# A change to a kernel

A Trainium2 kernel in raw Bass for eight cores. Each change is traced through the code before it is run; then its result is given, and at the end why.

## The inputs

From the reference program:

~~~python
kernel_name = 'mk_conv_preact_d2_conv_nchw256_b1e158'
_drawn_inputs = setup_inputs
def setup_inputs(seed: int = 0):
    np.random.seed(seed)
    _w = jnp.asarray
    def _rec_inputs():
        import jax
        import jax.numpy as jnp
        _gk = jax.random.key(seed)
        x = -0.000125 + 0.9999 * jax.random.normal(jax.random.fold_in(_gk, 1), (8, 256, 128, 128), jnp.float32)
        return x
    x = _rec_inputs()
    def _L0_conv_setup():
        import jax, jax.numpy as jnp
        import numpy as np
        HEADS = 4
        DIM_HEAD = 32
        EPS = 1e-05
        key = jax.random.key(seed)
        ks = jax.random.split(key, 4)
        B, dim, H, W = (8, 256, 128, 128)
        hidden = HEADS * DIM_HEAD
        x = jax.random.normal(ks[0], (B, dim, H, W), dtype=jnp.float32)
        qkv_w = jax.random.normal(ks[1], (3 * hidden, dim), dtype=jnp.float32) * (1.0 / np.sqrt(dim))
        conv_w = jax.random.normal(ks[2], (dim, hidden), dtype=jnp.float32) * (1.0 / np.sqrt(hidden))
        conv_b = jax.random.normal(ks[3], (dim,), dtype=jnp.float32) * 0.01
        gamma = jnp.ones((dim,), dtype=jnp.float32)
        beta = jnp.zeros((dim,), dtype=jnp.float32)
        return {'x': x, 'qkv_w': qkv_w, 'conv_w': conv_w, 'conv_b': conv_b, 'gamma': gamma, 'beta': beta}
    _L0_conv_all = _L0_conv_setup()
    _L0_conv_in = {k: v for k, v in _L0_conv_all.items() if k in ('qkv_w', 'conv_w', 'conv_b', 'gamma', 'beta', )}
    del _L0_conv_all
    def _L1_conv_setup():
        import jax, jax.numpy as jnp
        import numpy as np
        key = jax.random.key(seed)
        k1, k2, k3, k4 = jax.random.split(key, 4)
        B, C, O, H, W = (32, 256, 256, 56, 56)
        HID = max(C // 16, 8)
        x = jax.random.normal(k1, (B, C, H, W), dtype=jnp.float32)
        w_conv = jax.random.normal(k2, (O, C, 1, 1), dtype=jnp.float32) / np.sqrt(C)
        w_se1 = jax.random.normal(k3, (HID, C), dtype=jnp.float32) / np.sqrt(C)
        w_se_out = jax.random.normal(k4, (O * C, HID), dtype=jnp.float32) / np.sqrt(HID)
        return {'x': x, 'w_conv': w_conv, 'w_se1': w_se1, 'w_se_out': w_se_out}
    _L1_conv_all = _L1_conv_setup()
    _L1_conv_in = {k: v for k, v in _L1_conv_all.items() if k in ('w_conv', 'w_se1', 'w_se_out', )}
    del _L1_conv_all
    return {
        "x": x,
        "L0_conv_qkv_w": _L0_conv_in["qkv_w"],
        "L0_conv_conv_w": _L0_conv_in["conv_w"],
        "L0_conv_conv_b": _L0_conv_in["conv_b"],
        "L0_conv_gamma": _L0_conv_in["gamma"],
        "L0_conv_beta": _L0_conv_in["beta"],
        "L1_conv_w_conv": _L1_conv_in["w_conv"],
        "L1_conv_w_se1": _L1_conv_in["w_se1"],
        "L1_conv_w_se_out": _L1_conv_in["w_se_out"],
    }
def setup_inputs(seed=0):
    import zlib
    import numpy as np
    out = dict(_drawn_inputs(seed))
    spreads = {'L0_conv_gamma': (1.0, 0.6), 'L0_conv_beta': (0.0, 0.1)}
    factors = {'L0_conv_qkv_w': 8.0, 'L0_conv_conv_w': 8.0, 'L0_conv_conv_b': 8.0}
    for name, (base, spread) in spreads.items():
        noise = np.random.default_rng([zlib.crc32(name.encode()), seed]).standard_normal(out[name].shape)
        drawn = base * np.exp(spread * noise) if base else spread * noise
        out[name] = jnp.asarray(drawn.astype(out[name].dtype))
    for name, factor in factors.items():
        out[name] = (out[name] * factor).astype(out[name].dtype)
    return out
~~~

## The kernel

This version passes the check below. Parts that the changes do not touch are left out, as marked.

~~~python
import concourse.bass as bass
from concourse import mybir
from contextlib import ExitStack
F32 = mybir.dt.float32
F32R = mybir.dt.float32r
BF16 = mybir.dt.bfloat16
ALU = mybir.AluOpType
ACT = mybir.ActivationFunctionType
AXX = mybir.AxisListType.X
P = 128
HEADS, DH = 4, 32
HID = HEADS * DH
GC = 8
T = 512
NT = T // P
EPS = 1e-5
BIG = 3.0e38
PARTS = ((0, 0), (0, 1), (1, 0))
def block_program(nc, x, x_tok, qkv_t, conv_t, vecs_in, w1_t, se1_t, se_w, out):
    NCH = x.shape[0]
    NH = x.shape[2]
    N = NCH * T
    C = NH * P
    J = se1_t.shape[2]
    S1C = C + 2
    JS = P // J
    PAIRS = NCH // 2
    pieces = [(c, 2) for c in range(0, NCH - 8, 2)] + [(c, 1) for c in range(NCH - 8, NCH - 1)]
    q_dram = nc.dram_tensor("q_dram", (NCH, P, T), F32, kind="Internal").ap()
    se_dram = nc.dram_tensor("se_dram", (P, J // 2, C), F32, kind="Internal").ap()
    ctx = ExitStack()
    with ctx:
        def sb(name, shape, dtype=F32):
            return ctx.enter_context(nc.sbuf_tensor(name, shape, dtype))
        def sem(name):
            return ctx.enter_context(nc.semaphore(name))
        x_sb = sb("x_sb", [P, NCH, NH, T])
# ... lines 38 to 40 left out
        group = sb("group", [P, P])
        headmask = sb("headmask", [P, P])
        powers = sb("powers", [P, NH])
        wide = sb("wide", [P, NH * 3 * HID + NH * P])
        wT = wide[:, 0:NH * 3 * HID].rearrange("p (h o) -> p h o", h=NH)
        sT = wide[:, NH * 3 * HID:].rearrange("p (h c) -> p h c", h=NH)
        WB = wT[:, :, 0:C]
        wqk = sb("wqk", [P, 2, NH, 2 * HID], F32R)
        MThl = wqk[:, :, :, :].rearrange("p s h o -> p (s h o)")[:, 0:2 * C].rearrange("p (s c) -> p s c", s=2)
        convT = sb("convT", [P, C])
# ... lines 51 to 53 left out
        work = sb("work", [P, 8 * T])
# ... lines 55 to 61 left out
        WS = e_hl[:, :, :, :].rearrange("p t s c -> p (t s c)").rearrange("p (s h o) -> p s h o", s=2, h=NH)
# ... lines 63 to 77 left out
        MT = sb("MT", [P, C])
# ... lines 79 to 84 left out
        MOST = NCH - 10
        SIDE = [MOST + 2 * n for n in range(3)]
        side_mean, side_sq, side_dev, side_dd, side_d = (ctxm[:, n * len(SIDE):(n + 1) * len(SIDE)] for n in range(5))
        side_shift = ctxm[:, 32:34]
        MORE = MOST / (NCH - MOST)
        sm = sb("sm", [P, 22, NH])
        (DEV, SVAR, RR, NB, DELTA, D2, VB, RS, A, TT, CC, SQS, AD, MEAN1, VAR1, DEV1, S1, R1,
         VEC, DD, NM, MR) = (sm[:, n, :] for n in range(22))
        DEVS, D2S, VS = (sm[:, n:n + 2, :] for n in (0, 4, 6))
        pz = bn[:, :, :, :].rearrange("p h c s -> p (h c s)")[:, 0:C]
        spread = pz[:, :].rearrange("p (h c) -> p h c", h=NH)
        bn_rest = bn[:, :, :, :].rearrange("p h c s -> p (h c s)")[:, C:]
        qs = bn_rest[:, 0:NCH]
        qinv = bn_rest[:, NCH:NCH + 2 * NT * HEADS].rearrange("p (u a) -> p u a", u=2)
        DV, NADSQ, ADSQ, DEVSQ, MEANX = NM, SVAR, D2, DEV, VAR1
        hid = convT[:, 0:4]
        sq_cols = [convT[:, 4 + NH * n:4 + NH * (n + 1)] for n in range(PAIRS)]
        se1R = gram[:, :].rearrange("p (h m) -> p h m", h=NH)
        weights = sT[:, 1, :]
        xt_flat = xt_hl[:, :, :].rearrange("p t c -> p (t c)")
        pair_slots = [xhl[:, 0, :, :, :],
                      xt_flat[:, 0:4 * T].rearrange("p (c s n) -> p c s n", c=2, s=2),
                      qhl[:, :, :].rearrange("p c (s n) -> p c s n", s=2)]
        q_pairs = [pair_slots[n % 3] for n in range(PAIRS)]
        raw_slots = [work[:, 2 * w * T:2 * (w + 1) * T].rearrange("p (c n) -> p c n", c=2) for w in (3, 0, 1)]
        raw_slots = [xt[:, 0, :].rearrange("p (c n) -> p c n", c=2), raw_slots[0],
                     xt[:, 1, :].rearrange("p (c n) -> p c n", c=2)] + raw_slots[1:]
        raw_slot = [n % 5 for n in range(PAIRS)]
        raw_use = [raw_slot[:n + 1].count(raw_slot[n]) for n in range(PAIRS)]
        q_raw = [raw_slots[raw_slot[n]] for n in range(PAIRS)]
        scratch = work[:, 4 * T:6 * T].bitcast(BF16).rearrange("p (c n) -> p c n", c=4)
        scratch_last = [wide[:, h * T:(h + 1) * T].bitcast(BF16).rearrange("p (c n) -> p c n", c=2) for h in range(NH)]
        se_0 = work[:, :].rearrange("p (j o) -> p j o", j=J)
        se_1 = [xhl[:, 1, :, :, :].rearrange("p s h n -> p (s h n)").bitcast(F32).rearrange("p (j o) -> p j o", j=J // 2),
                xt[:, :, :].rearrange("p u c -> p (u c)").rearrange("p (j o) -> p j o", j=J // 2)]
        def se_sb(h, j):
            return se_0[:, j, :] if h == 0 else se_1[j // (J // 2)][:, j % (J // 2), :]
        x1_first = xt_flat[:, 0:4 * T].rearrange("p (s h n) -> p s h n", s=2, h=NH)
        PS = ctx.enter_context(nc.psum_tensor("PS", [P, 8, T], F32))
        ps_k = [PS[:, 0, :], PS[:, 7, :]]
        ps_qc, ps_qt, ps_eT, ps_qT = PS[:, 1, :], PS[:, 2, :], PS[:, 3, :], PS[:, 4, :]
        ps_S, ps_gram = PS[:, 5, 0:S1C], PS[:, 6, 0:2 * HID]
        mix_ring = [PS[:, 2 * n:2 * n + 2, :] for n in range(4)]
        ring = [PS[:, n, :] for n in (4, 5, 6, 7)]
        ps_sT, ps_ctx = [PS[:, 3, 0:P], PS[:, 2, 0:P]], PS[:, 3, C:C + P]
        ps_mt, ps_gm = PS[:, 5, 0:C], PS[:, 3, 0:C]
        ps_wb = [PS[:, 2, 0:C], PS[:, 3, 0:C]]
        ps_gmean1, ps_dev1, ps_hid, ps_const = PS[:, 0, 0:NH], PS[:, 0, 8:8 + NH], PS[:, 0, 16:17], PS[:, 0, 24:24 + NH]
        ps_gvar1 = PS[:, 1, 0:NH]
        ps_gmean, ps_gvar = (PS[:, 4, n:n + NH] for n in (0, 8))
        ps_ymean, ps_yvar = PS[:, 4, 64:64 + NH], PS[:, 6, 2 * HID:2 * HID + NH]
        ps_ctxm = PS[:, 7, 0:P]
        ps_qbias, ps_vbias = PS[:, 4, 0:1], PS[:, 0, P:2 * P]
        x_in = [sem(f"x_in{n}") for n in range(len(pieces))]
        x_last = [sem(f"x_last{h}") for h in range(NH)]
        wqk_in, wc_in, w1_in, se1_in, vec_in = (sem(n) for n in ("wqk_in", "wc_in", "w1_in", "se1_in", "vec_in"))
        se_bounced, se_in = sem("se_bounced"), [sem(f"se_in{h}") for h in range(NH)]
        pool_step, consts = sem("pool_step"), sem("consts")
        shift_seen, shift_ready, side_sums, side_ready = (sem(n) for n in ("shift_seen", "shift_ready", "side_sums", "side_ready"))
        xmost_ready, xstat_ready, xmean_ps, xvar_ready, xgvar_ps = (sem(n) for n in ("xmost_ready", "xstat_ready", "xmean_ps", "xvar_ready", "xgvar_ps"))
# ... lines 145 to 155 left out
        q_st = [sem(f"q_st{u}") for u in range(2)]
        sT_ps, sT_act, sT_dve, ctx_ps, ctxm_ready, mt_ps = (
            sem(n) for n in ("sT_ps", "sT_act", "sT_dve", "ctx_ps", "ctxm_ready", "mt_ps"))
        mth_ready, mtl_ready, mt_ready = (sem(n) for n in ("mth_ready", "mtl_ready", "mt_ready"))
        gram_ready, mu_ready, gm_ps, ymean_ps, pz_ready, yvar_ps, yvar_ready, a_ready = (
            sem(n) for n in ("gram_ready", "mu_ready", "gm_ps", "ymean_ps", "pz_ready", "yvar_ps", "yvar_ready", "a_ready"))
        q_in = [sem(f"q_in{n}") for n in range(5)]
        mixh_act, mixh_pool, mixl_ready = (sem(n) for n in ("mixh_act", "mixh_pool", "mixl_ready"))
        ring_full, ring_used, sq_done = sem("ring_full"), sem("ring_used"), sem("sq_done")
        mean1_ready, gmean1_ps, var1_ready, gvar1_ps, gvar1_ready, dev1_ready, vec1_ready = (
            sem(n) for n in ("mean1_ready", "gmean1_ps", "var1_ready", "gvar1_ps", "gvar1_ready", "dev1_ready", "vec1_ready"))
        se1r_ready, hidden_ps, hidden_exp, weights_ready = (sem(n) for n in ("se1r_ready", "hidden_ps", "hidden_exp", "weights_ready"))
        wb_ps, wb_ready, wsh_ready, ws_ready, const_ps = (
            sem(n) for n in ("wb_ps", "wb_ready", "wsh_ready", "ws_ready", "const_ps"))
        x1f_ready, x1h_ready, x1l_pool, x1l_dve, x1_used = (sem(n) for n in ("x1f_ready", "x1h_ready", "x1l_pool", "x1l_dve", "x1_used"))
        stored = sem("stored")
        SE_PIECES = 4
        SE_IN = [16 * 4, 16 * 3]
        MIXED = NH * PAIRS
        LOWS = PAIRS + 1
        WIDE = 5
        SQUARES = PAIRS - WIDE
        block = ctx.enter_context(nc.Block())
        def mix_high_ready(engine, n):
            engine.wait_ge(q_in[raw_slot[n]], 16 * raw_use[n])
            if n >= 3:
                engine.wait_ge(ring_full, NH * (n - 2))
            elif n == 0:
                engine.wait_ge(qc_ps, NCH - 1)
            elif n == 1:
                engine.wait_ge(S_ps, NCH)
            else:
                engine.wait_ge(gram_ps, NCH)
        @block.sync
        def _(sp):
            for n, (c, size) in enumerate(pieces):
                sp.dma_start(x_sb[:, c:c + size, :, :].rearrange("p c h n -> p c (h n)"),
                             x[c:c + size].rearrange("c p h n -> p c (h n)")).then_inc(x_in[n], 16)
                if n == 1:
                    sp.dma_start(wT[:, :, :], qkv_t).then_inc(wqk_in, 16)
            for h in range(NH):
                sp.dma_start(x_sb[:, NCH - 1, h, :], x[NCH - 1, :, h, :]).then_inc(x_last[h], 16)
            def load_tokens(g):
                u = g % 2
                if g >= 2:
                    sp.wait_ge(xtl_ready, g - 1)
                sp.dma_start(xt_v[:, u, :, :], x_tok[g]).then_inc(xt_in[u], 16)
            def spill(g):
                sp.wait_ge(qT_sb, g + 1)
                sp.dma_start(q_dram[g], qT[:, g % 2, :]).then_inc(q_st[g % 2], 16)
            def load_queries(n):
                if n >= 5:
                    sp.wait_ge(mixl_ready, n - 4 + LOWS - PAIRS)
                sp.dma_start(q_raw[n], q_dram[2 * n:2 * n + 2].rearrange("c p n -> p c n"))\
                  .then_inc(q_in[raw_slot[n]], 16)
            def load_se(h, k):
                js = slice(k * (J // SE_PIECES), (k + 1) * (J // SE_PIECES))
                dst = se_0 if h == 0 else xt[:, :, :].rearrange("p u c -> p (u c)").rearrange("p (j o) -> p j o", j=J // 2)
                off = 0 if h == 0 else J // 2
                sp.dma_start(dst[:, js.start - off:js.stop - off, :], se_w[h][:, js, :]).then_inc(se_in[h], 16)
            for h in range(NH):
                sp.wait_ge(x_last[h], 16)
            for g in range(2):
                load_tokens(g)
            sp.dma_start(convT[:, :], conv_t).then_inc(wc_in, 16)
            sp.dma_start(vecs[:, :, :], vecs_in).then_inc(vec_in, 16)
            sp.dma_start(w1T[:, :, :], w1_t).then_inc(w1_in, 16)
# ... lines 223 to 229 left out
            for u in range(2):
                sp.wait_ge(q_st[u], 16 * (NCH // 2 - 2))
            sp.wait_ge(xtl_ready, NCH - 1)
            load_queries(0)
# ... lines 234 to 243 left out
            spill(NCH - 1)
            for u in range(2):
                sp.wait_ge(q_st[u], 16 * (NCH // 2))
            sp.wait_ge(se_bounced, 16)
            sp.wait_ge(qc_ps, NCH)
            for n in range(5, PAIRS):
                load_queries(n)
                if n == 8:
                    sp.dma_start(se_1[0], se_dram).then_inc(se_in[1], 16)
            for low_of, h, k in ((11, 0, 3), (12, 1, 3), (13, 0, 0), (14, 0, 1), (15, 1, 2)):
                sp.wait_ge(mixl_ready, low_of + 1 + LOWS - PAIRS)
                load_se(h, k)
            sp.wait_ge(sq_done, NH * WIDE)
            load_se(0, 2)
            for n in range(NCH):
                if n < NCH - 1:
                    sp.wait_ge(ring_used, MIXED + NH * (n + 1))
                    sp.dma_start(out[n], x_sb[:, n, :, :]).then_inc(stored, 16)
                else:
                    for h in range(NH):
                        sp.wait_ge(ring_used, MIXED + NH * n + h + 1)
                        sp.dma_start(out[n, :, h, :], x_sb[:, n, h, :]).then_inc(stored, 16)
            sp.wait_ge(stored, 16 * (NCH - 1 + NH))
        @block.gpsimd
        def _(pool):
            gp = nc.gpsimd
            steps = [0]
            def step(ins):
                steps[0] += 1
                ins.then_inc(pool_step, 1)
                pool.wait_ge(pool_step, steps[0])
            step(gp.memset(ident[:, :], 0.0))
# ... lines 276 to 295 left out
            pool.sem_inc(shift_ready, 1)
            pool.wait_ge(side_sums, len(SIDE))
            step(gp.tensor_tensor(side_dev, side_mean, bn[:, 1, 0, 1:2].to_broadcast([P, len(SIDE)]), ALU.subtract))
            step(gp.tensor_tensor(side_dd, side_dev, side_dev, ALU.mult))
# ... lines 300 to 306 left out
            def low_tokens(g):
                pool.wait_ge(xth_ready, g + 1)
                gp.tensor_tensor(xt_hl[:, :, S1C:S1C + C], xt_v[:, g % 2, :, :], xt_hl[:, :, 0:C].bitcast(F32),
                                 ALU.subtract).then_inc(xtl_ready, 1)
            low_tokens(0)
            for g in range(NCH):
# ... lines 313 to 320 left out
                gp.tensor_tensor(qhl_tok[:, u, :, 1, :], q_tok[:, u, :, :], qhl_tok[:, u, :, 0, :].bitcast(F32),
                                 ALU.subtract).then_inc(ql_ready, 1)
            def mix_high(n):
                mix_high_ready(pool, n)
                gp.tensor_copy(q_pairs[n][:, :, 0, :], q_raw[n]).then_inc(mixh_pool, 1)
# ... lines 326 to 353 left out
            step(gp.tensor_tensor(CC, CC, vecs[:, 2, :], ALU.add))
            gp.tensor_tensor(MEAN1, CC, MEANX, ALU.add).then_inc(mean1_ready, 1)
            pool.wait_ge(se1_in, 16)
            gp.tensor_copy(se1R[:, :, :].rearrange("p h (j i) -> p (h j) i", i=JS),
                           se1T[:, :, :].rearrange("p h j -> p (h j)")[:, :, None].to_broadcast([P, NH * J, JS])).then_inc(se1r_ready, 1)
            pool.wait_ge(ring_full, NH * (PAIRS - 2))
            step(gp.tensor_copy(x1_first[:, 0, :, :], x_sb[:, 0, :, :]))
            gp.tensor_tensor(x1_first[:, 1, :, :], x_sb[:, 0, :, :], x1_first[:, 0, :, :].bitcast(F32),
                             ALU.subtract).then_inc(x1f_ready, 1)
            pool.wait_ge(gvar1_ready, 1)
            step(gp.tensor_tensor(R1, S1, powers[:, :], ALU.pow))
            gp.tensor_tensor(DV, DEV1, R1, ALU.mult).then_inc(dev1_ready, 1)
            pool.wait_ge(weights_ready, 1)
            def low(n, h):
                pool.wait_ge(x1h_ready, NH * (n - 1) + h + 1)
                b = (n + 1) % 2
                gp.tensor_tensor(xhl[:, b, 1, h, :], x_sb[:, n, h, :], xhl[:, b, 0, h, :].bitcast(F32),
                                 ALU.subtract).then_inc(x1l_pool, 1)
# ... lines 372 to 376 left out
        def _(act):
# ... lines 378 to 382 left out
            def high(g):
                if g >= 2:
                    act.wait_ge(qc_ps, g - 1)
                sc.activation(xhl[:, g % 2, 0, :, :], x_sb[:, g, :, :], ACT.Copy).then_inc(xh_ready, 1)
            act.wait_ge(x_in[0], 16)
            for g in range(2):
                high(g)
            act.wait_ge(shift_ready, 1)
            for n, c in enumerate(SIDE):
                for k in range(2):
                    if c + k < NCH - 8:
                        act.wait_ge(x_in[(c + k) // 2], 16)
                    else:
                        act.wait_ge(x_in[(NCH - 8) // 2 + c + k - (NCH - 8)], 16)
                sc.activation(side_out[:, 2 * n, :, :], x_sb[:, c:c + 2, 1, :], ACT.Copy, scale=1.0 / (2 * T),
                              accum_out=side_mean[:, n:n + 1])
# ... lines 399 to 401 left out
            for w in (1, 0):
                cols = slice(w * HID, (w + 1) * HID)
                for h in range(NH):
                    sc.activation(wqk[:, 0, h, cols], wT[:, h, cols], ACT.Copy, scale=RR[:, h:h + 1]).then_inc(wh_ready, 1)
            def exp_k(g):
                u = g % 2
                act.wait_ge(negmax_ready, g + 1)
                if g >= 2:
                    act.wait_ge(eT_ps, g - 1)
                sc.activation(e_k[:, u, :], ps_k[u], ACT.Exp, bias=shifts[:, (g + 1) % 3, 0:1]).then_inc(ek_ready, 1)
            def rescale(g):
                u = g % 2
                if g >= 2:
                    act.wait_ge(acc_done, g - 1)
                sc.activation(alpha[:, u:u + 1], shifts[:, g % 3, 0:1], ACT.Exp, scale=-1.0,
                              bias=shifts[:, (g + 1) % 3, 0:1]).then_inc(alpha_ready, 1)
            def copy_eT(g):
                act.wait_ge(eT_ps, g + 1)
                if g >= 1:
                    act.wait_ge(S_ps, g)
                sc.activation(e_hl[:, :, 0, :], ps_eT.rearrange("p (t c) -> p t c", t=NT), ACT.Copy).then_inc(eh_ready, 1)
            def high_tokens(g):
                act.wait_ge(xt_in[g % 2], 16 * (g // 2 + 1))
                if g >= 1:
                    act.wait_ge(S_ps, g)
                sc.activation(xt_hl[:, :, 0:C], xt_v[:, g % 2, :, :], ACT.Copy).then_inc(xth_ready, 1)
            def copy_qc(g):
                act.wait_ge(qc_ps, g + 1)
                if g >= 2:
                    act.wait_ge(qt_ps, g - 1)
                sc.activation(qc[:, g % 2, :], ps_qc, ACT.Identity, bias=qbias[:, 0:1]).then_inc(qc_sb, 1)
            def exp_q(g):
                act.wait_ge(q_shift, g + 1)
                sc.activation(q_sb[:, g % 2, :, :], q_sb[:, g % 2, :, :], ACT.Exp).then_inc(q_exp, 1)
            def high_q(g):
                act.wait_ge(qn_ready, g + 1)
                if g >= 2:
                    act.wait_ge(gram_ps, g - 1)
                sc.activation(qhl_tok[:, g % 2, :, 0, :], q_tok[:, g % 2, :, :], ACT.Copy).then_inc(qh_ready, 1)
            def copy_qT(g):
                act.wait_ge(qT_ps, g + 1)
                if g >= 2:
                    act.wait_ge(q_st[g % 2], 16 * (g // 2))
                sc.activation(qT[:, g % 2, :], ps_qT, ACT.Copy, accum_out=qs[:, g:g + 1]).then_inc(qT_sb, 1)
            high_tokens(0)
            act.wait_ge(qbias_ps, 1)
            sc.activation(qbias[:, :], ps_qbias, ACT.Copy).then_inc(qbias_ready, 1)
            for g in range(NCH + 1):
                if g >= 1:
# ... lines 451 to 467 left out
            act.wait_ge(vbias_ps, 1)
            sc.activation(vbias[:, :], ps_vbias, ACT.Copy).then_inc(vbias_ready, 1)
            def mix_high(n):
                mix_high_ready(act, n)
                sc.activation(q_pairs[n][:, :, 0, :], q_raw[n], ACT.Copy).then_inc(mixh_act, 1)
            mix_high(0)
            high_q(NCH - 1)
            act.wait_ge(sT_ps, 1)
            sc.activation(sT[:, 0, :], ps_sT[0], ACT.Copy, scale=RR[:, 0:1]).then_inc(sT_act, 1)
            copy_qT(NCH - 1)
            mix_high(1)
            act.wait_ge(mt_ps, 1)
            sc.activation(MT[:, :], ps_mt, ACT.Copy).then_inc(mt_ready, 1)
            sc.activation(MThl[:, 0, :], ps_mt, ACT.Copy).then_inc(mth_ready, 1)
            def squares(n, h):
                pairs = (2 * n, 2) if n < WIDE else (WIDE + n, 1)
                act.wait_ge(ring_used, NH * (sum(pairs) - 1) + h + 1)
                earlier = NH * n + h - (n > WIDE)
                if earlier >= 1:
                    act.wait_ge(sq_done, earlier)
                sc.activation(scratch if pairs[1] == 2 else scratch_last[h], x_sb[:, 2 * pairs[0]:2 * sum(pairs), h, :], ACT.Square,
                              scale=float(N) ** -0.5, bias=NB[:, h:h + 1], accum_out=sq_cols[n][:, h:h + 1]).then_inc(sq_done, 1)
            mix_high(2)
            mix_high(4)
            for u in range(2):
                act.wait_ge(q_st[u], 16 * (NCH // 2))
            for n in range(SQUARES):
                squares(n, 0)
                if 2 * n + 6 < PAIRS:
                    mix_high(2 * n + 6)
                squares(n, 1)
            def high_mixed(n):
                for h in range(NH):
                    if n == 1:
                        act.wait_ge(ring_full, MIXED)
                    elif n == 2:
                        act.wait_ge(wb_ps, NH)
                    elif h == 0:
                        act.wait_ge(x1_used, n - 2)
                    else:
                        act.wait_ge(ring_full, MIXED + NH * (n - 1))
                    sc.activation(xhl[:, (n + 1) % 2, 0, h, :], x_sb[:, n, h, :], ACT.Copy).then_inc(x1h_ready, 1)
            high_mixed(1)
            act.wait_ge(hidden_ps, 1)
            sc.activation(hid[:, 0:1], ps_hid, ACT.Exp, scale=-1.0).then_inc(hidden_exp, 1)
            for h in range(NH):
                act.wait_ge(wb_ps, h + 1)
                sc.activation(WS[:, 0, h, :], ps_wb[h], ACT.Copy, scale=R1[:, h:h + 1]).then_inc(wsh_ready, 1)
            for n in range(2, NCH):
                high_mixed(n)
        @block.tensor
        def _(pe):
            mm = nc.tensor.matmul
            transpose = nc.tensor.transpose
            pe.wait_ge(consts, 1)
            def warm(n, dst=ps_k[0]):
                for _ in range(n):
                    mm(dst[:, 0:P], ident[:, :], ident[:, :], start=True, stop=True)
            pe.wait_ge(xmost_ready, 1)
            mm(ps_gmean, group[:, :], CC, start=True, stop=False)
            pe.wait_ge(x_in[-1], 16)
            warm(10)
            pe.wait_ge(xstat_ready, 1)
            mm(ps_gmean, group[:, :], mv[:, 1, :, 0], start=False, stop=True).then_inc(xmean_ps, 1)
            warm(3)
            pe.wait_ge(xvar_ready, 1)
            for n in range(2):
                ins = mm(ps_gvar, group[:, :], VS[:, n, :], start=(n == 0), stop=(n == 1))
            ins.then_inc(xgvar_ps, 1)
            def project(dst, g, w):
                n = 0
                for h in range(NH):
                    if g == 0:
                        pe.wait_ge(wh_ready, NH * (1 - w) + h + 1)
                    for a, b in PARTS:
                        if g == 0 and a == 1:
                            pe.wait_ge(wl_ready, NH * (1 - w) + h + 1)
                        last = mm(dst, wqk[:, a, h, w * HID:(w + 1) * HID], xhl[:, g % 2, b, h, :],
                                  start=(n == 0), stop=(n == len(PARTS) * NH - 1))
                        n += 1
                return last
            def product_k(g):
                pe.wait_ge(xl_ready, g + 1)
                if g >= 2:
                    pe.wait_ge(ek_ready, g - 1)
                project(ps_k[g % 2], g, 1).then_inc(k_ps, 1)
            def product_q(g):
                if g >= 1:
                    pe.wait_ge(qc_sb, g)
                project(ps_qc, g, 0).then_inc(qc_ps, 1)
            def tokens_of(dst, src):
                for t in range(NT):
                    last = transpose(dst[:, t * P:(t + 1) * P], src[:, t * P:(t + 1) * P], ident[:, :])
                return last
            def transpose_k(g):
                pe.wait_ge(ek_ready, g + 1)
                if g >= 1:
                    pe.wait_ge(el_ready, g)
                tokens_of(ps_eT, e_k[:, g % 2, :]).then_inc(eT_ps, 1)
            def transpose_q(g):
                pe.wait_ge(qc_sb, g + 1)
                if g >= 1:
                    pe.wait_ge(q_shift, g)
                tokens_of(ps_qt, qc[:, g % 2, :]).then_inc(qt_ps, 1)
            def transpose_back(g):
                pe.wait_ge(qn_ready, g + 1)
                if g >= 1:
                    pe.wait_ge(qT_sb, g)
                for t in range(NT):
                    last = transpose(ps_qT[:, t * P:(t + 1) * P], q_tok[:, g % 2, t, :], ident[:, :])
                last.then_inc(qT_ps, 1)
            def product_S(g):
                pe.wait_ge(el_ready, g + 1)
                pe.wait_ge(xtl_ready, g + 1)
                if g >= 1:
                    pe.wait_ge(acc_done, g)
                for t in range(NT):
                    high, low = xt_hl[:, t, 0:S1C], xt_hl[:, t, S1C:S1C + C]
                    mm(ps_S, e_hl[:, t, 0, :], high, start=(t == 0), stop=False)
                    mm(ps_S[:, 0:C], e_hl[:, t, 0, :], low, start=False, stop=False)
                    last = mm(ps_S, e_hl[:, t, 1, :], high, start=False, stop=(t == NT - 1))
                last.then_inc(S_ps, 1)
            def gram_matrix(g):
                pe.wait_ge(ql_ready, g + 1)
                for t in range(NT):
                    last = mm(ps_gram, qhl_tok[:, g % 2, t, 0, :],
                              qhl_tok[:, g % 2, t, :, :].rearrange("p s c -> p (s c)"),
                              start=(g == 0 and t == 0), stop=(g == NCH - 1 and t == NT - 1))
                last.then_inc(gram_ps, 1)
            warm(6)
            for g in range(NCH):
# ... lines 599 to 642 left out
            pe.wait_ge(ctxm_ready, 1)
            mm(ps_mt, ctxm[:, :], convT[:, :], start=True, stop=True).then_inc(mt_ps, 1)
            def mixed(n):
                pe.wait_ge(mixl_ready, n + 1 if n == 0 else n + 1 + LOWS - PAIRS)
                for h in range(NH):
                    if n >= 2:
                        pe.wait_ge(ring_used, NH * (n - 2) + h + 1)
                    for c in range(2):
                        for m, (a, b) in enumerate(PARTS):
                            last = mm(mix_ring[n % 2 * NH + h][:, c, :], MThl[:, a, h * P:(h + 1) * P],
                                      q_pairs[n][:, c, b, :], start=(m == 0), stop=(m == len(PARTS) - 1))
                    last.then_inc(ring_full, 1)
            pe.wait_ge(qc_sb, NCH)
            pe.wait_ge(q_shift, NCH)
            warm(2)
            pe.wait_ge(mt_ready, 1)
            pe.wait_ge(gram_ready, 1)
            mm(ps_gm, gram_q[:, :], MT[:, :], start=True, stop=True).then_inc(gm_ps, 1)
            pe.wait_ge(mu_ready, 1)
            for h in range(NH):
# ... lines 663 to 668 left out
            for n in range(PAIRS):
# ... lines 670 to 673 left out
                mixed(n)
            pe.wait_ge(mean1_ready, 1)
            pe.wait_ge(ring_used, MIXED - 3)
            mm(ps_gmean1, group[:, :], MEAN1, start=True, stop=True).then_inc(gmean1_ps, 1)
            mm(ps_gvar1, group[:, :], NADSQ, start=True, stop=False)
            pe.wait_ge(w1_in, 16)
            pe.wait_ge(ring_used, MIXED - 2)
            for h in range(NH):
                mm(ps_wb[h], ident[:, :], w1T[:, h, :], start=True, stop=False)
            for n in range(SQUARES):
                if n == SQUARES - 1:
                    pe.wait_ge(vec1_ready, 1)
                    mm(ps_gvar1, group[:, :], DEVSQ, start=False, stop=False)
                    pe.wait_ge(ring_used, MIXED)
                    warm(2, ring[3])
                pe.wait_ge(sq_done, NH * (n + 1))
                ins = mm(ps_gvar1, group[:, :], sq_cols[n], start=False, stop=(n == SQUARES - 1))
            ins.then_inc(gvar1_ps, 1)
            warm(2, ring[3])
            pe.wait_ge(se1r_ready, 1)
            pe.wait_ge(dev1_ready, 1)
            for h in range(NH):
                ins = mm(ps_hid, se1R[:, h, :], DV[:, h:h + 1], start=(h == 0), stop=(h == NH - 1))
            ins.then_inc(hidden_ps, 1)
            warm(1, ring[3])
            pe.wait_ge(weights_ready, 1)
            for h in range(NH):
                pe.wait_ge(se_in[h], SE_IN[h])
                for v in range(P // (4 * JS)):
                    for q in range(4):
                        ins = mm(ps_wb[h][32 * q:32 * (q + 1), :], weights[:, 32 * v:32 * (v + 1)],
                                 se_sb(h, 4 * q + v), start=False, stop=(v == 3))
                ins.then_inc(wb_ps, 1)
            for n in range(NCH):
                parts = x1_first if n == 0 else xhl[:, (n + 1) % 2, :, :, :]
                for o in range(NH):
                    pe.wait_ge(ring_used, MIXED + NH * (n - 2) + o + 1)
                order = [(h, o) for h in range(NH) for o in range(NH)]
                if n == NCH - 1:
                    order.sort(key=lambda ho: ho[1])
                for h, o in order:
                    if n == 0:
                        pe.wait_ge(ws_ready, h + 1)
                        pe.wait_ge(x1f_ready, 1)
                    elif h == 0 or n == 1:
                        pe.wait_ge(x1l_pool, n + (n > 1) + h)
                    else:
                        pe.wait_ge(x1l_dve, n - 1)
                    for m, (a, b) in enumerate(PARTS):
                        last = mm(ring[n % 2 * NH + o], WS[:, a, h, o * P:(o + 1) * P], parts[:, b, h, :],
                                  start=(h == 0 and m == 0), stop=(h == NH - 1 and m == len(PARTS) - 1))
                    if h == NH - 1:
                        last.then_inc(ring_full, 1)
                    elif o == NH - 1 and n > 0:
                        last.then_inc(x1_used, 1)
                if n == 0:
                    pe.wait_ge(wb_ready, NH)
                    for o in range(NH):
                        for h in range(NH):
# ... lines 733 to 736 left out
        def _(dve):
            v_ = nc.vector
            def low(g):
                dve.wait_ge(xh_ready, g + 1)
                v_.tensor_tensor(xhl[:, g % 2, 1, :, :], x_sb[:, g, :, :], xhl[:, g % 2, 0, :, :].bitcast(F32),
                                 ALU.subtract).then_inc(xl_ready, 1)
# ... lines 743 to 750 left out
            for n, (c0, size) in enumerate(pieces):
                dve.wait_ge(x_in[n], 16)
                for c in range(c0, c0 + size):
                    for h in range(NH):
# ... lines 755 to 780 left out
            v_.scalar_tensor_tensor(VS[:, 0, :], D2S[:, 0, :], MORE, TT, ALU.mult, ALU.add)
            v_.tensor_tensor(VS[:, 1, :], D2S[:, 1, :], mv[:, 1, :, 1], ALU.add).then_inc(xvar_ready, 1)
            v_.tensor_tensor(meanx[:, :], CC, mv[:, 1, :, 0], ALU.add)
            dve.drain()
            v_.tensor_scalar(NB, meanx[:, :], -(float(N) ** -0.5) / (MORE + 1.0), None, ALU.mult)
            v_.tensor_scalar(meanx[:, :], meanx[:, :], 1.0 / (MORE + 1.0), None, ALU.mult)
            dve.wait_ge(xgvar_ps, 1)
            v_.tensor_scalar(S1, ps_gvar, 1.0 / (MORE + 1.0), EPS, ALU.mult, ALU.add).then_inc(xgvar_ready, 1)
            for w in (1, 0):
                cols = slice(w * HID, (w + 1) * HID)
                for h in range(NH):
                    dve.wait_ge(wh_ready, NH * (1 - w) + h + 1)
                    v_.scalar_tensor_tensor(wqk[:, 1, h, cols], wT[:, h, cols], RR[:, h:h + 1],
                                            wqk[:, 0, h, cols].bitcast(F32), ALU.mult, ALU.subtract).then_inc(wl_ready, 1)
            dve.wait_ge(xdev_ready, 1)
            v_.tensor_tensor(MR, NM, RR, ALU.mult).then_inc(mr_ready, 1)
# ... lines 797 to 800 left out
            def maximum_k(g):
                u = g % 2
                dve.wait_ge(k_ps, g + 1)
                v_.tensor_reduce(shifts[:, g % 3, 1:2], ps_k[u], axis=AXX, op=ALU.max, negate=True)
                dve.drain()
                if g >= 2:
                    dve.wait_ge(alpha_ready, g - 1)
                v_.tensor_reduce(shifts[:, (g + 1) % 3, 0:1], shifts[:, g % 3, :], axis=AXX, op=ALU.min)\
                  .then_inc(negmax_ready, 1)
            def shift_q(g):
                u = g % 2
                dve.wait_ge(qt_ps, g + 1)
                q4 = ps_qt.rearrange("p (t e d) -> p t e d", t=NT, d=DH)
                qm4 = qm[:, :].rearrange("p (t e) -> p t e", e=HEADS)
                v_.tensor_reduce(qm4, q4, axis=AXX, op=ALU.max)
                dve.drain()
                if g >= 2:
                    dve.wait_ge(qT_ps, g - 1)
                    dve.wait_ge(ql_ready, g - 1)
                v_.tensor_tensor(q_sb[:, u, :, :].rearrange("p (t e) d -> p t e d", e=HEADS), q4,
                                 qm4[:, :, :, None].to_broadcast([P, NT, HEADS, DH]), ALU.subtract).then_inc(q_shift, 1)
            def sums_q(g):
                u = g % 2
                dve.wait_ge(q_exp, g + 1)
                v_.tensor_reduce(qsum[:, :], q_sb[:, u, :, :], axis=AXX, op=ALU.add)
                dve.drain()
                if g >= 2:
                    dve.wait_ge(qn_ready, g - 1)
                v_.reciprocal(qinv[:, u, :], qsum[:, :]).then_inc(q_inv, 1)
            def accumulate(g):
                u = g % 2
                dve.wait_ge(S_ps, g + 1)
                dve.wait_ge(alpha_ready, g + 1)
                v_.scalar_tensor_tensor(acc[:, :], acc[:, :], alpha[:, u:u + 1], ps_S, ALU.mult, ALU.add)\
                  .then_inc(acc_done, 1)
            def low_e(g):
                dve.wait_ge(eh_ready, g + 1)
                v_.tensor_tensor(e_hl[:, :, 1, :], ps_eT.rearrange("p (t c) -> p t c", t=NT),
                                 e_hl[:, :, 0, :].bitcast(F32), ALU.subtract).then_inc(el_ready, 1)
# ... lines 840 to 890 left out
            def add_mixed(n):
                for h in range(NH):
                    dve.wait_ge(ring_full, NH * n + h + 1)
                    v_.scalar_tensor_tensor(x_sb[:, 2 * n:2 * n + 2, h, :], mix_ring[n % 2 * NH + h], A[:, h:h + 1],
                                            x_sb[:, 2 * n:2 * n + 2, h, :], ALU.mult, ALU.add).then_inc(ring_used, 1)
            dve.wait_ge(a_ready, 1)
            for n in range(PAIRS):
                add_mixed(n)
            dve.wait_ge(gmean1_ps, 1)
            v_.tensor_tensor(DEV1, MEAN1, ps_gmean1, ALU.subtract)
            v_.tensor_tensor(ps_dev1, MEAN1, ps_gmean1, ALU.subtract)
            v_.tensor_tensor(VEC, CC, ps_gmean1, ALU.subtract)
            dve.drain()
            v_.tensor_tensor(DEVSQ, ps_dev1, DEV1, ALU.mult).then_inc(vec1_ready, 1)
            dve.wait_ge(gvar1_ps, 1)
            v_.tensor_scalar(S1, ps_gvar1, EPS, None, ALU.add).then_inc(gvar1_ready, 1)
            dve.wait_ge(dev1_ready, 1)
            v_.tensor_tensor(VEC, VEC, R1, ALU.mult)
            dve.wait_ge(hidden_exp, 1)
            v_.tensor_scalar(hid[:, 1:2], hid[:, 0:1], 1.0, None, ALU.add)
            v_.tensor_copy(hid[:, 2:3], ps_hid)
            dve.drain()
            v_.reciprocal(hid[:, 3:4], hid[:, 1:2])
            dve.drain()
            v_.tensor_scalar(weights, spots[:, :], hid[:, 2:3], hid[:, 3:4], ALU.mult, ALU.mult).then_inc(weights_ready, 1)
            for h in range(NH):
                dve.wait_ge(wsh_ready, h + 1)
                v_.scalar_tensor_tensor(WS[:, 1, h, :], ps_wb[h], R1[:, h:h + 1],
                                        WS[:, 0, h, :].bitcast(F32), ALU.mult, ALU.subtract).then_inc(ws_ready, 1)
            for h in range(NH):
                v_.tensor_copy(WB[:, h, :], ps_wb[h]).then_inc(wb_ready, 1)
            for n in range(NCH):
                if 2 <= n + 1 < NCH:
                    dve.wait_ge(x1h_ready, NH * (n + 1))
                    v_.tensor_tensor(xhl[:, n % 2, 1, 1, :], x_sb[:, n + 1, 1, :],
                                     xhl[:, n % 2, 0, 1, :].bitcast(F32), ALU.subtract).then_inc(x1l_dve, 1)
                if n == 0:
                    dve.wait_ge(const_ps, 1)
                    v_.tensor_tensor(DD, CC, ps_const, ALU.add)
                    dve.drain()
                for o in range(NH):
                    dve.wait_ge(ring_full, MIXED + NH * n + o + 1)
                    v_.scalar_tensor_tensor(x_sb[:, n, o, :], ring[n % 2 * NH + o], DD[:, o:o + 1], x_sb[:, n, o, :],
                                            ALU.add, ALU.add).then_inc(ring_used, 1)
def kernel(x, L0_conv_qkv_w, L0_conv_conv_w, L0_conv_conv_b, L0_conv_gamma, L0_conv_beta,
           L1_conv_w_conv, L1_conv_w_se1, L1_conv_w_se_out):
    import numpy as np
    import concourse.bacc as bacc
    from concourse.bass_utils import run_bass_kernel_spmd
    x = np.asarray(x)
    B, C, H, W = x.shape
    N, NH = H * W, C // P
    NCH = N // T
    by_half = lambda w: np.ascontiguousarray(np.asarray(w).reshape(NH, P, -1).transpose(1, 0, 2))
    vectors = np.stack([np.asarray(v).reshape(NH, P) for v in (L0_conv_conv_b, L0_conv_gamma, L0_conv_beta)])
    w_conv = np.asarray(L1_conv_w_conv)[:, :, 0, 0]
    J = np.asarray(L1_conv_w_se1).shape[0]
    weights = {
        "qkv_t": by_half(np.asarray(L0_conv_qkv_w).T),
        "conv_t": np.ascontiguousarray(np.asarray(L0_conv_conv_w).T),
        "vecs_in": np.ascontiguousarray(vectors.transpose(2, 0, 1)),
        "w1_t": by_half(w_conv.T),
        "se1_t": by_half(np.asarray(L1_conv_w_se1).T),
        "se_w": np.ascontiguousarray(np.asarray(L1_conv_w_se_out).reshape(-1, NH, J, P // J, J).transpose(1, 4, 3, 2, 0))
                .reshape(NH, P, J, -1),
    }
    maps = []
    for b in range(B):
        image = x[b].reshape(NH, P, NCH, T)
        tokens = x[b].reshape(C, NCH, NT, P)
        maps.append({"x": np.ascontiguousarray(image.transpose(2, 1, 0, 3)),
                     "x_tok": np.ascontiguousarray(tokens.transpose(1, 3, 2, 0)), **weights})
    nc = bacc.Bacc("TRN2", target_bir_lowering=False, num_devices=B)
    ins = [nc.dram_tensor(name, a.shape, mybir.dt.from_np(a.dtype), kind="ExternalInput").ap()
           for name, a in maps[0].items()]
    out = nc.dram_tensor("x2", maps[0]["x"].shape, F32, kind="ExternalOutput").ap()
    block_program(nc, *ins, out)
    r = run_bass_kernel_spmd(nc, maps, core_ids=list(range(B)))
    images = [r.results[b]["x2"].transpose(2, 1, 0, 3).reshape(C, H, W) for b in range(B)]
    return np.stack(images)
~~~

## The check

Each version is built for the chip and then run in the instruction-level simulator with its race detector on. The run must end, and the outputs must be finite and agree with the reference within bounds. A version can fail by a data race, a semaphore race, a deadlock, NaN or inf, wrong values, a read of memory that it has not written, or a refusal by the build. The simulator fills memory that was never written with NaN and refuses most reads of bytes that still belong to an earlier tile. The race detector takes semaphore waits and drains, with what follows from them, as order. Queue order serves between TensorE's matmuls and transposes, except in the row-tile case below; on another engine it does not order a compute instruction's write after an earlier compute instruction's read, whatever the distance. It also counts as data races, when nothing orders them, two engines on one PSUM bank and 32-partition quadrant, reads included; two matmuls from different row tiles of one tiling mode into one bank and quadrant; and two Pool instructions in which different Q7 cores both read or both write the same 16 partitions, the cores being counted from each operand's start partition. A wait on an engine's compute instruction covers its earlier compute instructions. Most reads of SBUF or PSUM bytes last written under another tensor's name are refused, padding included.

## Change 1, to the kernel above

~~~diff
--- before.py
+++ after.py
@@ -98,6 +98,7 @@
         qinv = bn_rest[:, NCH:NCH + 2 * NT * HEADS].rearrange("p (u a) -> p u a", u=2)
         DV, NADSQ, ADSQ, DEVSQ, MEANX = NM, SVAR, D2, DEV, VAR1
         hid = convT[:, 0:4]
+        sq_all = convT[:, 4:4 + NH * PAIRS].rearrange("p (n h) -> p h n", h=NH)
         sq_cols = [convT[:, 4 + NH * n:4 + NH * (n + 1)] for n in range(PAIRS)]
         se1R = gram[:, :].rearrange("p (h m) -> p h m", h=NH)
         weights = sT[:, 1, :]
@@ -112,8 +113,7 @@
         raw_slot = [n % 5 for n in range(PAIRS)]
         raw_use = [raw_slot[:n + 1].count(raw_slot[n]) for n in range(PAIRS)]
         q_raw = [raw_slots[raw_slot[n]] for n in range(PAIRS)]
-        scratch = work[:, 4 * T:6 * T].bitcast(BF16).rearrange("p (c n) -> p c n", c=4)
-        scratch_last = [wide[:, h * T:(h + 1) * T].bitcast(BF16).rearrange("p (c n) -> p c n", c=2) for h in range(NH)]
+        scratch = [wide[:, h * T:(h + 1) * T].bitcast(BF16).rearrange("p (c n) -> p c n", c=2) for h in range(NH)]
         se_0 = work[:, :].rearrange("p (j o) -> p j o", j=J)
         se_1 = [xhl[:, 1, :, :, :].rearrange("p s h n -> p (s h n)").bitcast(F32).rearrange("p (j o) -> p j o", j=J // 2),
                 xt[:, :, :].rearrange("p u c -> p (u c)").rearrange("p (j o) -> p j o", j=J // 2)]
@@ -131,6 +131,8 @@
         ps_wb = [PS[:, 2, 0:C], PS[:, 3, 0:C]]
         ps_gmean1, ps_dev1, ps_hid, ps_const = PS[:, 0, 0:NH], PS[:, 0, 8:8 + NH], PS[:, 0, 16:17], PS[:, 0, 24:24 + NH]
         ps_gvar1 = PS[:, 1, 0:NH]
+        def final(n, o, cols):
+            return (PS[:, 3, :] if cols.start else ring[n % 2 * NH + o])[:, cols]
         ps_gmean, ps_gvar = (PS[:, 4, n:n + NH] for n in (0, 8))
         ps_ymean, ps_yvar = PS[:, 4, 64:64 + NH], PS[:, 6, 2 * HID:2 * HID + NH]
         ps_ctxm = PS[:, 7, 0:P]
@@ -162,8 +164,8 @@
         q_in = [sem(f"q_in{n}") for n in range(5)]
         mixh_act, mixh_pool, mixl_ready = (sem(n) for n in ("mixh_act", "mixh_pool", "mixl_ready"))
         ring_full, ring_used, sq_done = sem("ring_full"), sem("ring_used"), sem("sq_done")
-        mean1_ready, gmean1_ps, var1_ready, gvar1_ps, gvar1_ready, dev1_ready, vec1_ready = (
-            sem(n) for n in ("mean1_ready", "gmean1_ps", "var1_ready", "gvar1_ps", "gvar1_ready", "dev1_ready", "vec1_ready"))
+        mean1_ready, gmean1_ps, var1_ready, gvar1_ps, gvar1_ready, dev1_ready, vec1_ready, sqs_ready = (
+            sem(n) for n in ("mean1_ready", "gmean1_ps", "var1_ready", "gvar1_ps", "gvar1_ready", "dev1_ready", "vec1_ready", "sqs_ready"))
         se1r_ready, hidden_ps, hidden_exp, weights_ready = (sem(n) for n in ("se1r_ready", "hidden_ps", "hidden_exp", "weights_ready"))
         wb_ps, wb_ready, wsh_ready, ws_ready, const_ps = (
             sem(n) for n in ("wb_ps", "wb_ready", "wsh_ready", "ws_ready", "const_ps"))
@@ -172,9 +174,8 @@
         SE_PIECES = 4
         SE_IN = [16 * 4, 16 * 3]
         MIXED = NH * PAIRS
+        LAST = ((0, slice(0, T)), (1, slice(0, T // 2)), (1, slice(T // 2, T)))
         LOWS = PAIRS + 1
-        WIDE = 5
-        SQUARES = PAIRS - WIDE
         block = ctx.enter_context(nc.Block())
         def mix_high_ready(engine, n):
             engine.wait_ge(q_in[raw_slot[n]], 16 * raw_use[n])
@@ -250,20 +251,18 @@
                 load_queries(n)
                 if n == 8:
                     sp.dma_start(se_1[0], se_dram).then_inc(se_in[1], 16)
-            for low_of, h, k in ((11, 0, 3), (12, 1, 3), (13, 0, 0), (14, 0, 1), (15, 1, 2)):
+            for low_of, h, k in ((11, 0, 3), (12, 1, 3), (12, 0, 2), (13, 0, 0), (14, 0, 1), (15, 1, 2)):
                 sp.wait_ge(mixl_ready, low_of + 1 + LOWS - PAIRS)
                 load_se(h, k)
-            sp.wait_ge(sq_done, NH * WIDE)
-            load_se(0, 2)
             for n in range(NCH):
                 if n < NCH - 1:
                     sp.wait_ge(ring_used, MIXED + NH * (n + 1))
                     sp.dma_start(out[n], x_sb[:, n, :, :]).then_inc(stored, 16)
                 else:
-                    for h in range(NH):
-                        sp.wait_ge(ring_used, MIXED + NH * n + h + 1)
-                        sp.dma_start(out[n, :, h, :], x_sb[:, n, h, :]).then_inc(stored, 16)
-            sp.wait_ge(stored, 16 * (NCH - 1 + NH))
+                    for k, (h, cols) in enumerate(LAST):
+                        sp.wait_ge(ring_used, MIXED + NH * n + k + 1)
+                        sp.dma_start(out[n, :, h, cols], x_sb[:, n, h, cols]).then_inc(stored, 16)
+            sp.wait_ge(stored, 16 * (NCH - 1 + len(LAST)))
         @block.gpsimd
         def _(pool):
             gp = nc.gpsimd
@@ -480,21 +479,16 @@
             sc.activation(MT[:, :], ps_mt, ACT.Copy).then_inc(mt_ready, 1)
             sc.activation(MThl[:, 0, :], ps_mt, ACT.Copy).then_inc(mth_ready, 1)
             def squares(n, h):
-                pairs = (2 * n, 2) if n < WIDE else (WIDE + n, 1)
-                act.wait_ge(ring_used, NH * (sum(pairs) - 1) + h + 1)
-                earlier = NH * n + h - (n > WIDE)
-                if earlier >= 1:
-                    act.wait_ge(sq_done, earlier)
-                sc.activation(scratch if pairs[1] == 2 else scratch_last[h], x_sb[:, 2 * pairs[0]:2 * sum(pairs), h, :], ACT.Square,
+                act.wait_ge(ring_used, NH * n + h + 1)
+                if n >= 1:
+                    act.wait_ge(sq_done, NH * (n - 1) + h + 1)
+                sc.activation(scratch[h], x_sb[:, 2 * n:2 * n + 2, h, :], ACT.Square,
                               scale=float(N) ** -0.5, bias=NB[:, h:h + 1], accum_out=sq_cols[n][:, h:h + 1]).then_inc(sq_done, 1)
             mix_high(2)
-            mix_high(4)
-            for u in range(2):
-                act.wait_ge(q_st[u], 16 * (NCH // 2))
-            for n in range(SQUARES):
+            for n in range(PAIRS):
                 squares(n, 0)
-                if 2 * n + 6 < PAIRS:
-                    mix_high(2 * n + 6)
+                if n % 2 == 0 and n + 4 < PAIRS:
+                    mix_high(n + 4)
                 squares(n, 1)
             def high_mixed(n):
                 for h in range(NH):
@@ -525,8 +519,8 @@
                     mm(dst[:, 0:P], ident[:, :], ident[:, :], start=True, stop=True)
             pe.wait_ge(xmost_ready, 1)
             mm(ps_gmean, group[:, :], CC, start=True, stop=False)
-            pe.wait_ge(x_in[-1], 16)
-            warm(10)
+            pe.wait_ge(x_in[-3], 16)
+            warm(9)
             pe.wait_ge(xstat_ready, 1)
             mm(ps_gmean, group[:, :], mv[:, 1, :, 0], start=False, stop=True).then_inc(xmean_ps, 1)
             warm(3)
@@ -680,22 +674,22 @@
             pe.wait_ge(ring_used, MIXED - 2)
             for h in range(NH):
                 mm(ps_wb[h], ident[:, :], w1T[:, h, :], start=True, stop=False)
-            for n in range(SQUARES):
-                if n == SQUARES - 1:
-                    pe.wait_ge(vec1_ready, 1)
-                    mm(ps_gvar1, group[:, :], DEVSQ, start=False, stop=False)
-                    pe.wait_ge(ring_used, MIXED)
-                    warm(2, ring[3])
+            pe.wait_ge(vec1_ready, 1)
+            mm(ps_gvar1, group[:, :], DEVSQ, start=False, stop=False)
+            warm(3, ring[3])
+            pe.wait_ge(sqs_ready, 1)
+            mm(ps_gvar1, group[:, :], SQS, start=False, stop=False)
+            for n in range(PAIRS - 2, PAIRS):
                 pe.wait_ge(sq_done, NH * (n + 1))
-                ins = mm(ps_gvar1, group[:, :], sq_cols[n], start=False, stop=(n == SQUARES - 1))
+                ins = mm(ps_gvar1, group[:, :], sq_cols[n], start=False, stop=(n == PAIRS - 1))
             ins.then_inc(gvar1_ps, 1)
-            warm(2, ring[3])
+            warm(5, ring[3])
             pe.wait_ge(se1r_ready, 1)
             pe.wait_ge(dev1_ready, 1)
             for h in range(NH):
                 ins = mm(ps_hid, se1R[:, h, :], DV[:, h:h + 1], start=(h == 0), stop=(h == NH - 1))
             ins.then_inc(hidden_ps, 1)
-            warm(1, ring[3])
+            warm(4, ring[3])
             pe.wait_ge(weights_ready, 1)
             for h in range(NH):
                 pe.wait_ge(se_in[h], SE_IN[h])
@@ -708,10 +702,10 @@
                 parts = x1_first if n == 0 else xhl[:, (n + 1) % 2, :, :, :]
                 for o in range(NH):
                     pe.wait_ge(ring_used, MIXED + NH * (n - 2) + o + 1)
-                order = [(h, o) for h in range(NH) for o in range(NH)]
+                order = [(h, o, slice(0, T)) for h in range(NH) for o in range(NH)]
                 if n == NCH - 1:
-                    order.sort(key=lambda ho: ho[1])
-                for h, o in order:
+                    order = [(h, o, cols) for o, cols in LAST for h in range(NH)]
+                for h, o, cols in order:
                     if n == 0:
                         pe.wait_ge(ws_ready, h + 1)
                         pe.wait_ge(x1f_ready, 1)
@@ -720,7 +714,7 @@
                     else:
                         pe.wait_ge(x1l_dve, n - 1)
                     for m, (a, b) in enumerate(PARTS):
-                        last = mm(ring[n % 2 * NH + o], WS[:, a, h, o * P:(o + 1) * P], parts[:, b, h, :],
+                        last = mm(final(n, o, cols), WS[:, a, h, o * P:(o + 1) * P], parts[:, b, h, cols],
                                   start=(h == 0 and m == 0), stop=(h == NH - 1 and m == len(PARTS) - 1))
                     if h == NH - 1:
                         last.then_inc(ring_full, 1)
@@ -902,6 +896,8 @@
             v_.tensor_tensor(VEC, CC, ps_gmean1, ALU.subtract)
             dve.drain()
             v_.tensor_tensor(DEVSQ, ps_dev1, DEV1, ALU.mult).then_inc(vec1_ready, 1)
+            dve.wait_ge(sq_done, NH * (PAIRS - 2))
+            v_.tensor_reduce(SQS, sq_all[:, :, 0:PAIRS - 2], axis=AXX, op=ALU.add).then_inc(sqs_ready, 1)
             dve.wait_ge(gvar1_ps, 1)
             v_.tensor_scalar(S1, ps_gvar1, EPS, None, ALU.add).then_inc(gvar1_ready, 1)
             dve.wait_ge(dev1_ready, 1)
@@ -928,9 +924,9 @@
                     dve.wait_ge(const_ps, 1)
                     v_.tensor_tensor(DD, CC, ps_const, ALU.add)
                     dve.drain()
-                for o in range(NH):
-                    dve.wait_ge(ring_full, MIXED + NH * n + o + 1)
-                    v_.scalar_tensor_tensor(x_sb[:, n, o, :], ring[n % 2 * NH + o], DD[:, o:o + 1], x_sb[:, n, o, :],
+                for k, (o, cols) in enumerate(LAST if n == NCH - 1 else [(o, slice(0, T)) for o in range(NH)]):
+                    dve.wait_ge(ring_full, MIXED + NH * n + k + 1)
+                    v_.scalar_tensor_tensor(x_sb[:, n, o, cols], final(n, o, cols), DD[:, o:o + 1], x_sb[:, n, o, cols],
                                             ALU.add, ALU.add).then_inc(ring_used, 1)
 def kernel(x, L0_conv_qkv_w, L0_conv_conv_w, L0_conv_conv_b, L0_conv_gamma, L0_conv_beta,
            L1_conv_w_conv, L1_conv_w_se1, L1_conv_w_se_out):
~~~

### Trace

**Step 1. The diff, hunk by hunk.** Sizes: NCH=32, NH=2, T=512, C=256, PAIRS=16, J=16, MIXED=32, LOWS=17.
- `sq_all`: a view of `convT` columns 4:36, as [P,2,16].
- `scratch`: leaves `work[4T:6T]` and becomes two halves of `wide`, 0:512 and 512:1024, for every pair.
- `final`: a PSUM choice; a nonzero `cols.start` selects bank 3.
- `sqs_ready`: a new semaphore.
- `LAST`: three final pieces; `WIDE` and `SQUARES` go.
- SP: `load_se(0, 2)` moves earlier, among the other `load_se` calls, and loses its `sq_done` wait; the last stores are three.
- ACT: `squares` works per pair; `mix_high(4)` moves; the `q_st` waits go.
- PE: warm counts; `x_in[-3]` for `x_in[-1]`; the `gvar1` sum; the `ring_used` MIXED wait goes; last-chunk order.
- DVE: a reduce into `SQS`; three last adds.

**Step 2. Shapes of the squares.** `wide` has 2*384+256 = 1024 fp32 columns. Each half is 512 fp32, or 1024 bf16, viewed as [2,512]. It matches `x_sb[:, 2*n:2*n+2, h, :]`. The accumulator columns run to 4+2*16=36 of 256. No operand is out of range.

**Step 3. Does the scratch overwrite live bytes of `wide`?** `scratch[1]` covers `sT` (768:1024) from the first pair onward, not only late pairs. `squares(0,0)` waits `ring_used` 1, incremented by DVE after `ring_full` 1, incremented by PE in `mixed(0)`. PE issues that after `mm(ps_mt, ctxm[:, :], ...)`, and `ctxm` comes from the `sT` product. So the projection weights and `sT` have been consumed, and the ACT write of `sT[:, 0, :]` is ordered by the same chain. The later writers of those bytes are `weights` (896:1024) and `WB`. DVE reaches them after `gvar1_ps`, whose PE increment follows `pe.wait_ge(sq_done, NH * (n + 1))` at n=15, value 32. Both ends close. The bytes keep the name `wide`.

**Step 4. Writes of successive squares to one scratch half.** For n=0 there is no wait and the halves differ. `squares(1,0)` waits 1, the completion of `squares(0,0)`; `squares(1,1)` waits 2; `squares(15,1)` waits 30, which is `squares(14,1)`. The wait always names the same h one pair earlier. `ring_used` for (15,1) is 32, the last `add_mixed`. Reads of `x_sb` are ordered.

**Step 5. The removed `q_st` waits on ACT.** They stood before writes into `work[4T:6T]`. ACT now writes `wide` there, and `mix_high` writes `q_pairs` slots in `xhl`, `xt_hl` and `qhl`, none in `work`. The `q_raw` reads keep their `q_in` wait through `mix_high_ready`. Nothing printed still needs the removed waits.

**Step 6. Does ACT's new order deadlock?** The old set was 0,1,2,4 then 6 to 14 even. The new loop gives n=0→4, 2→6, 4→8, 6→10, 8→12, 10→14; n=12 would give 16 and is excluded. The set is equal. At n=0, `squares(0,0)` needs `mixed(0)` and `a_ready`; then `mix_high(4)` needs `ring_full` 4, that is `mixed(1)`. At n=6, `squares(6,0)` needs `mixed(6)`, whose high was issued at n=2; `mix_high(10)` needs `ring_full` 16, that is `mixed(7)`, an odd pair handled by Pool. At n=10, `mix_high(14)` needs `mixed(11)`. No printed edge returns to a later ACT instruction. One residue: if Pool waited for pair 4's high before `a_ready`, a cycle would exist. The deciding `mix_low` lines are left out, so this is not decided here.

**Step 7. `load_se(0, 2)` earlier.** It writes `se_0` rows 8:12, columns 2048:3072 = 4T:6T. Raw slots use 0:2T, 2T:4T, 6T:8T, never this range, and the old scratch is gone. SP itself waited for both `q_st` at 256 beforehand, and `mixl_ready` for pair 12 follows mixed products. `se_in[0]` still receives four DMAs (64), and `se_in[1]` three (48), matching `SE_IN`. Closed.

**Step 8. Early warming.** `x_in[-3]` is chunk 28's piece. `warm(9)` reads `ident` (after `consts`) and writes bank 0; `ps_gmean` is bank 4. The true data dependency is `xstat_ready`, still waited for. Harmless.

**Step 9. The `gvar1` sum and `SQS`.** Pairs 0..13 go into `SQS` and 14, 15 go as columns: all sixteen, each once. DVE waits `sq_done` 28, the completion of `squares(13,1)`. `sq_all[:, :, 0:14]` spans columns 4:32; ACT may meanwhile write 32:36, disjoint. The output is [P,2] fp32, and PE reads it after `sqs_ready`. Earlier uses of `SQS` may lie in left-out lines. The bank 1 group starts at `NADSQ` and stops at n=15; warms use bank 7, so their `start=True` clears no bits in bank 1.

**Step 10. Is `warm(3, ring[3])` still guarded without `ring_used` MIXED?** Bank 7 is read by the last `add_mixed`. PE first waits `vec1_ready`, incremented by a DVE instruction after all `add_mixed`, and a wait covers earlier instructions of that engine. The guard was redundant. `warm(5)` and `warm(4)` follow it; bank 7 has no reader until chunk 1.

**Step 11. The last chunk.** For n=31, pieces go to bank 6 in full, bank 7 columns 0:256, and bank 3 columns 256:512. PE increments `ring_full` at h=1 for each: 95, 96, 97. DVE waits 32+62+k+1 = 95, 96, 97, and SP's waits on `ring_used` have the same three values. `stored` reaches 16*34. Could PE write the half that DVE is reading? The two halves of o=1 lie in banks 7 and 3, so the same-bank rule in the Trainium skill's PSUM page is not met. Bank 3's earlier reader is DVE's `WB` copy; PE waits `ring_used` 92, far behind it on DVE. Banks 6 and 7 were freed by chunk 29, also at 92.

**Step 12. `x1_used` counts.** The branch `o == NH - 1` now fires twice at n=31, giving 32 in all. The highest wait is `x1_used` 29, met before either increment. DMAs of a finished half read columns that DVE no longer writes.

**Step 13. Weighing.** No fault follows from the printed lines. The riskiest new access is the early scratch over `sT`, closed at the start by `act.wait_ge(ring_used, NH * n + h + 1)` and at the end by the `sq_done` 32 wait before `gvar1_ps`. The reservations are Pool's left-out order around `a_ready` and unseen uses of `SQS`. The forecast is a pass.

Verdict before the run: it passes the check (chance of passing: 85 in 100).

### Result

The version passed the check. It also gave the right result on a Trainium2 chip.

## Why change 1 passed

A near version failed with a data race:

~~~text
PsumBankConflict: PSUM bank conflict (core 0): DVE READ(PS) and the earlier PE WRITE(PS) both use PSUM bank 7, partitions 0-31, and nothing orders them: the earlier instruction is PE instruction #1966 and engine DVE is only synchronized with PE instructions through #1960.
Prior Instruction I-4417 :  PE Matmult out=[dt.float32@PS_set+3840:[[4096, 128], [1, 256]]] in=[dt.float32r@xhl_set+768:[[4096, 128], [1, 256]], dt.float32r@e_hl_set+896:[[1024, 128], [1, 128]]] start_tensor_calc=False stop_tensor_calc=True tile_size=(128, 128) tile_position=(0, 0)  update:S[ring_full]++1
[cut]
~~~

From that version to this one:

~~~diff
--- before.py
+++ after.py
@@ -132,4 +132,6 @@
         ps_gmean1, ps_dev1, ps_hid, ps_const = PS[:, 0, 0:NH], PS[:, 0, 8:8 + NH], PS[:, 0, 16:17], PS[:, 0, 24:24 + NH]
         ps_gvar1 = PS[:, 1, 0:NH]
+        def final(n, o, cols):
+            return (PS[:, 3, :] if cols.start else ring[n % 2 * NH + o])[:, cols]
         ps_gmean, ps_gvar = (PS[:, 4, n:n + NH] for n in (0, 8))
         ps_ymean, ps_yvar = PS[:, 4, 64:64 + NH], PS[:, 6, 2 * HID:2 * HID + NH]
@@ -713,5 +715,5 @@
                         pe.wait_ge(x1l_dve, n - 1)
                     for m, (a, b) in enumerate(PARTS):
-                        last = mm(ring[n % 2 * NH + o][:, cols], WS[:, a, h, o * P:(o + 1) * P], parts[:, b, h, cols],
+                        last = mm(final(n, o, cols), WS[:, a, h, o * P:(o + 1) * P], parts[:, b, h, cols],
                                   start=(h == 0 and m == 0), stop=(h == NH - 1 and m == len(PARTS) - 1))
                     if h == NH - 1:
@@ -925,5 +927,5 @@
                 for k, (o, cols) in enumerate(LAST if n == NCH - 1 else [(o, slice(0, T)) for o in range(NH)]):
                     dve.wait_ge(ring_full, MIXED + NH * n + k + 1)
-                    v_.scalar_tensor_tensor(x_sb[:, n, o, cols], ring[n % 2 * NH + o][:, cols], DD[:, o:o + 1], x_sb[:, n, o, cols],
+                    v_.scalar_tensor_tensor(x_sb[:, n, o, cols], final(n, o, cols), DD[:, o:o + 1], x_sb[:, n, o, cols],
                                             ALU.add, ALU.add).then_inc(ring_used, 1)
 def kernel(x, L0_conv_qkv_w, L0_conv_conv_w, L0_conv_conv_b, L0_conv_gamma, L0_conv_beta,
~~~

The last chunk splits half o=1 into two column pieces so that DVE can add the first while PE makes the second. In one bank that overlap is a conflict even though the columns are disjoint. The line that keeps it right is `return (PS[:, 3, :] if cols.start else ring[n % 2 * NH + o])[:, cols]`: columns 0:256 go to bank 7 and columns 256:512 to bank 3.

The near version used `ring[n % 2 * NH + o][:, cols]` for both pieces. Its message shows a PE write at `PS_set+3840`, which is 7*512+256: the second half of bank 7, 256 columns. DVE was synchronized only through #1960; #1966 is six matmuls later, one piece (two h times three `PARTS`). #1966 carries the `ring_full` increment that ends the second piece, so #1960 is the one that ended the first piece and brought `ring_full` to 96; the DVE read is the add of the first piece, which waits for 96. The rule is the check's and the message's; the PSUM page agrees that a different address in the same bank and quadrant still collides.

Bank 3 is free by then. Its last earlier users are the `ps_wb[1]` group and its readers: ACT's `WS` copy, ordered by `wsh_ready`, then DVE's `WS` and `WB` operations. PE's waits for `ring_used` 91 and 92 cover them.

The trace in hindsight. The forecast was right. Step 11 decided it: it asked whether PE could write the half that DVE is reading, and answered with banks 7 and 3. The near version's message shows that this question was the real one. Step 13 nevertheless ranked the `wide` scratch as the riskiest access, above the split.

Step 3 rested partly on left-out `sT` lines, step 6 on Pool's order around `a_ready` and step 9 on unseen uses of `SQS`. The simulator pass settles that no deadlock and no reported race arose there. The chip run adds a right result, not proof that every schedule is free of races.

To carry over. When a PSUM result is split into column pieces so that one engine reads a piece while TensorE writes the next, check that the pieces lie in different banks (or quadrants), and that the borrowed bank's earlier readers are ordered before the new write.
